# A change to a kernel

A Trainium2 kernel in raw Bass. Each change is traced through the code before it is run; then its result is given, and at the end why.

## The inputs

From the reference program:

~~~python
kernel_name = 'mk_metaformer_d1_conv_nhwc1024_r4_0f139f'
~~~

The reference program's inputs, by name, type and shape:

~~~text
x: float32 [8, 16, 16, 256]
L0_conv_Wq: float32 [256, 256]
L0_conv_bq: float32 [256]
L0_conv_Wk: float32 [256, 256]
L0_conv_bk: float32 [256]
L0_conv_Wv: float32 [256, 256]
L0_conv_bv: float32 [256]
L0_conv_Wo: float32 [256, 256]
L0_conv_bo: float32 [256]
L0_conv_sigma: float32 [1]
L0_ffn_wg: float32 [256, 8]
L0_ffn_w1: float32 [8, 256, 1024]
L0_ffn_w2: float32 [8, 1024, 256]
~~~

## The kernel

This version passes the check below. Parts that the changes do not touch are left out, as marked.

~~~python
import numpy as np
from contextlib import ExitStack
import concourse.bass as bass
from concourse import mybir
B, HH, WW, D = 8, 16, 16, 256
TB = HH * WW
N = B * TB
P = 128
DC = D // P
NT = N // P
E, F = 8, 1024
CAP = N // E
FC = F // P
EPS_C, EPS_T = 1e-6, 1e-5
COL_TOK, COL_GATE, COL_NMR, COL_RSTD = D, D + 1, D + 2, D + 3
RW = D + 4
VW = D + E
# ... lines 18 to 24 stand in the diff
    k = np.arange(P)
    kk = np.arange(TB)
    same_row = (p[:, None] // WW) == (k[None, :] // WW)
    dist_row = np.where(same_row, (p[:, None] % WW - k[None, :] % WW) ** 2, 0)
    same_col = (p[:, None] % WW) == (kk[None, :] % WW)
    dist_col = [np.where(same_col, ((t * P + p[:, None]) // WW - kk[None, :] // WW) ** 2, 0) for t in range(TB // P)]
    upper = k[:, None] <= k[None, :]
# ... lines 32 to 34 left out
    token = (np.arange(NT)[None, :] * P + p[:, None]).astype(np.int32)
    return np.ascontiguousarray(table), ident, np.ascontiguousarray(token)
TABLE_W = 3 * P + 3 * TB + 2 * E
def wait_apart(eng, sem, value, passed):
    wait(eng, sem, value)
    eng.sem_inc(passed, 1)
def wait(eng, sem, value):
    if isinstance(value, int) and value <= 0:
        return
    eng.wait_ge(sem, value)
class Chain:
    def __init__(self, eng, sem, start, steps):
        self.eng, self.sem, self.start, self.steps, self.n = eng, sem, start, steps, 0
# ... lines 48 to 50 left out
    def done(self, instruction=None):
        if instruction is not None:
# ... lines 53 to 56 left out
def build(nc, x, Wq, bq, Wk, bk, Wv, bv, Wo, bo, sigma, wg, w1, w2, tables_in, eye, tokens, slots, out):
    f32, f32r, f16, bf16, i32, u32 = mybir.dt.float32, mybir.dt.float32r, mybir.dt.float16, mybir.dt.bfloat16, mybir.dt.int32, mybir.dt.uint32
    ALU, ACT, AX = mybir.AluOpType, mybir.ActivationFunctionType, mybir.AxisListType
    ctx = ExitStack()
    with ctx:
        def sb(name, shape, dt=f32):
            return ctx.enter_context(nc.sbuf_tensor(name, shape, dt))
        def bank(name):
            return ctx.enter_context(nc.psum_tensor(name, [P, 512], f32))
        def sem(name):
            return ctx.enter_context(nc.semaphore(name))
# ... lines 68 to 73 left out
        token = sb("token", [P, NT], i32)
        upper = sb("upper", [P, P], bf16)
        ones = sb("ones", [P, P], bf16)
        w1_in_sb, w2_in_sb = sb("w1_in_sb", [P, DC, F]), sb("w2_in_sb", [P, FC, D])
        wq_sb, wk_sb, wv_sb, wo_sb = (w2_in_sb[:, DC * n:DC * (n + 1), :] for n in range(4))
# ... lines 79 to 81 left out
        bo_sb = sb("bo_sb", [P, D])
# ... lines 83 to 86 left out
        a_high, a_low = (sb(f"a_{n}", [P, DC, D], f32r) for n in ("high", "low"))
        woT = sb("woT", [P, DC, D])
        m_high, m_low = (sb(f"m_{n}", [P, DC, MW], f32r) for n in ("high", "low"))
# ... lines 90 to 92 left out
        obias = sb("obias", [P, D])
        scrap = sb("scrap", [P, 1])
        minus_half = sb("minus_half", [P, NT])
        sl_sb = sb("sl", [P, NT * RW])
        sl = sl_sb[:, :].rearrange("p (t r) -> p t r", t=NT)
        x_sb = sl_sb[:, 0:NT * D].rearrange("p (t d) -> p t d", t=NT)
# ... lines 99 to 101 left out
        xn = sb("xn", [P, 2, D])
        xb = [sb(f"xb{j}", [P, 2, D]) for j in range(2)]
        xT_high, xT_low = ([sb(f"xT_{n}{j}", [P, DC, TB], f32r) for j in range(2)] for n in ("high", "low"))
        qT_high, qT_low = (sb(f"qT_{n}", [P, DC, TB], f32r) for n in ("high", "low"))
        v_sb = [sb(f"v_sb{j}", [P, 2, VW]) for j in range(2)]
        x_logit = sb("x_logit", [P, 2, E])
        pre_logit = [sb(f"pre_logit{j}", [P, 2, E]) for j in range(2)]
        s_row, s_col = sb("s_row", [P, 2, P]), sb("s_col", [P, 2, TB])
        top, ntop = sb("top", [P, 2, 2]), sb("ntop", [P, 2, 2])
        e_row, e_col = sb("e_row", [P, 2, P]), sb("e_col", [P, 2, TB])
        esum, einv = sb("esum", [P, 4]), sb("einv", [P, 4])
# ... lines 113 to 118 stand in the diff
        ranked, rmax = sb("ranked", [P, 2, E]), sb("rmax", [P, 2])
        chosen = sb("chosen", [P, 2, E], bf16)
        both = sb("both", [P, E], bf16)
        before = [sb(f"before{j}", [P, E], bf16) for j in range(2)]
        gsum = sb("gsum", [P, 2])
        counted, loc, over, place_of = sb("counted", [P, 2, E]), sb("loc", [P, 2]), sb("over", [P, 2]), sb("place_of", [P, 2])
        slot = [sb(f"slot{j}", [P, 2], i32) for j in range(2)]
        empty = sb("empty", [P, RW])
        xs = [sb(f"xs{j}", [P, 2, D]) for j in range(2)]
        xg_high, xg_low = ([sb(f"xg_{n}{j}", [P, DC, CAP], f32r) for j in range(2)] for n in ("high", "low"))
        w1_high, w1_low = ([sb(f"w1_{n}{j}", [P, DC, F], f32r) for j in range(2)] for n in ("high", "low"))
        w2_high, w2_low = ([sb(f"w2_{n}{j}", [P, FC, D], f32r) for j in range(2)] for n in ("high", "low"))
        h_high, h_low = ([sb(f"h_{n}{j}", [P, FC, CAP], f32r) for j in range(2)] for n in ("high", "low"))
        y = [sb(f"y{j}", [P, 2, D]) for j in range(2)]
        goal = [sb(f"goal{j}", [P, 2], i32) for j in range(2)]
# ... lines 134 to 138 left out
        ps_xT, ps_q, ps_s, ps_pT = (halves(b[:, :]) for b in (bank_xT, bank_q, bank_s, bank_pT))
        ps_v, ps_o = two_banks("banks_v"), two_banks("banks_o")
        ps_count = bank_pT[:, 0:2 * E].rearrange("p (a b) -> p a b", a=2)
        ps_wgsum, ps_qbias, ps_obias = bank_pT[:, 0:E], bank_pT[:, E:E + DC], ps_o[:, 1, 0:D]
        ps_ow, ps_wo_wgc = ps_o[:, 0, 0:E], ps_o[:, 0, E:E + DC * E].rearrange("p (a b) -> p a b", a=DC)
        ps_h = [ps_xT, ps_q, ps_s, halves(ps_v[:, 0, :])]
        ps_y = [halves(ps_v[:, 1, :]), ps_pT]
        ps_gT = [halves(ps_o[:, j, :]) for j in range(2)]
        ps_y_last = [ps_gT[0][:, 0, :], ps_y[1][:, 1, :]]
        const_in, eye_in, weights_in, wv_in, small_in, wg_in, token_in = (sem(n) for n in (
            "const_in", "eye_in", "weights_in", "wv_in", "small_in", "wg_in", "token_in"))
        bq_in, rows_in = sem("bq_in"), sem("rows_in")
        x_in = [sem(f"x_in{j}") for j in range(len(X_GROUPS))]
        w1_in, w2_in = sem("w1_in"), sem("w2_in")
        w1_high_ready, w1_split, w2_high_ready, w2_split = (sem(n) for n in ("w1_high_ready", "w1_split", "w2_high_ready", "w2_split"))
        row_free, y_free = sem("row_free"), sem("y_free")
        slots_in = [sem(f"slots_in{j}") for j in range(2)]
        x2_stored = [sem(f"x2_stored{j}") for j in range(2)]
        row_sent = [sem(f"row_sent{j}") for j in range(2)]
        y_sent = [sem(f"y_sent{j}") for j in range(2)]
        slots_empty, empty_ready = sem("slots_empty"), sem("empty_ready")
        tables = sem("tables")
        setup_step = sem("setup_step")
        fold_a, fold_wo, fold_m = sem("fold_a"), sem("fold_wo"), sem("fold_m")
        qbias_made, wgsum_made, wo_wgc_made, obias_made = (sem(n) for n in ("qbias_made", "wgsum_made", "wo_wgc_made", "obias_made"))
        a_high_ready, a_ready, wo_ready, m_high_ready, m_ready, b_ready = (sem(n) for n in (
            "a_high_ready", "a_ready", "wo_ready", "m_high_ready", "m_ready", "b_ready"))
        wgc_ready, wo_wgc_ready, qbias_ready = sem("wgc_ready"), sem("wo_wgc_ready"), sem("qbias_ready")
        var_ready, rstd_ready, nmr_ready, std_ready = (sem(n) for n in ("var_ready", "rstd_ready", "nmr_ready", "std_ready"))
        xn_ready, xb_ready = sem("xn_ready"), sem("xb_ready")
        xT_made, xT_high_ready, xT_ready = sem("xT_made"), sem("xT_high_ready"), sem("xT_ready")
        q_made, q_high_ready, q_ready = sem("q_made"), sem("q_high_ready"), sem("q_ready")
# ... lines 171 to 175 left out
        o_made, x2_ready = sem("o_made"), sem("x2_ready")
        var2_ready, rstd2_ready = sem("var2_ready"), sem("rstd2_ready")
        shifted_ready, lexp_ready = sem("shifted_ready"), sem("lexp_ready")
        chosen_ready, count_made, count_read, slot_ready = (sem(n) for n in ("chosen_ready", "count_made", "count_read", "slot_ready"))
        token_ready = sem("token_ready")
        max_step = sem("max_step")
        attn_step, norm_step, place_step = sem("attn_step"), sem("norm_step"), sem("place_step")
        xs_ready, gT_made, gT_ready = sem("xs_ready"), sem("gT_made"), sem("gT_ready")
        xg_split, h_made, h_high_ready, h_split = sem("xg_split"), sem("h_made"), sem("h_high_ready"), sem("h_split")
# ... lines 185 to 190 left out
        out_view = out_rows.rearrange("(t p) d -> p t d", p=P)
        slots_view = slots.rearrange("(t p) r -> p t r", p=P)
        w1_view = w1.rearrange("e (c p) f -> e p c f", p=P)
        w2_view = w2.rearrange("e (c p) d -> e p c d", p=P)
        def matrix(w):
            return w.rearrange("(c p) d -> p c d", p=P)
        def pairs(eng, first, last, body):
            assert (last - first) % 2 == 1
            with eng.Fori(0, (last - first + 1) // 2) as turn:
                for step in range(2):
                    n = first + step
                    body(turn + n // 2, n % 2)
        def peeled(n, body, **how):
# ... lines 204 to 209 stand in the diff
            pairs(eng, 2, B - 3, body)
            peeled(B - 2, body, last_but_one=True)
            peeled(B - 1, body, last_but_one=True, last=True)
        @block.sync
        def _(sp):
# ... lines 215 to 222 stand in the diff
                sp.dma_start(wg_sb[:, :, :], wg.rearrange("(c p) e -> p c e", p=P)).then_inc(wg_in, 16)
                sp.dma_start(wv_sb, matrix(Wv)).then_inc(wv_in, 16)
                for columns, b in ((bv_sb, bv), (bo_cols, bo)):
                    sp.dma_start(columns[:, :], b.rearrange("(c p) -> p c", p=P)).then_inc(small_in, 16)
            sp.dma_start(table[:, :], tables_in).then_inc(const_in, 16)
            sp.dma_start(w1_in_sb[:, :, :], w1_view[0]).then_inc(w1_in, 16)
            for g in range(2, len(X_GROUPS)):
                load_x(g)
            sp.dma_start(token[:, :], tokens).then_inc(token_in, 16)
            sp.sem_inc(row_free, 4)
            sp.wait_ge(xT_made, 1)
            sp.wait_ge(empty_ready, 1)
            sp.dma_start(slots_view, empty[:, None, :].to_broadcast([P, NT, RW])).then_inc(slots_empty, 16)
            sp.wait_ge(m_ready, 1)
# ... lines 237 to 243 stand in the diff
                sp.sem_inc(row_free, 1)
            peeled(0, store_x2)
            sp.wait_ge(w1_split, 1)
            sp.dma_start(w1_in_sb[:, :, :], w1_view[1]).then_inc(w1_in, 16)
            pairs(sp, 1, B - 2, store_x2)
            peeled(B - 1, store_x2)
            def load_slots(k, j):
                wait(sp, slots_in[j], 16 * k)
                sp.dma_start(sl[:, bass.ds(4 * k + 2 * j, 2), :], slots_view[:, bass.ds(4 * k + 2 * j, 2), :]).then_inc(slots_in[j], 16)
            peeled(0, load_slots)
            peeled(1, load_slots)
# ... lines 255 to 259 left out
            sp.sem_inc(y_free, 2)
            def load_weights(k, j, w1_too=True):
# ... lines 262 to 268 left out
                sp.sem_inc(y_free, 1)
# ... lines 270 to 275 left out
        def _(pool):
            nc.gpsimd.memset(empty[:, :], 0.0).then_inc(token_ready, 1)
            pool.wait_ge(token_ready, 1)
            nc.gpsimd.memset(empty[:, COL_TOK:COL_TOK + 1].bitcast(i32), NOWHERE).then_inc(empty_ready, 1)
            nc.gpsimd.dma_start(sigma_sb[:, :], sigma[None, :].to_broadcast([P, 1])).then_inc(rows_in, 16)
            nc.gpsimd.dma_start(bo_sb[:, :], bo[None, :].to_broadcast([P, D])).then_inc(rows_in, 16)
            def first_rstd(g):
                a, b = X_GROUPS[g]
                pool.wait_ge(var_ready, g + 1)
                nc.gpsimd.tensor_tensor(rstd[:, a:b], var_eps[:, a:b], minus_half[:, a:b], ALU.pow).then_inc(rstd_ready, 1)
                pool.wait_ge(rstd_ready, g + 1)
                nc.gpsimd.tensor_tensor(nmr[:, a:b], minus_mean[:, a:b], rstd[:, a:b], ALU.mult).then_inc(nmr_ready, 1)
                nc.gpsimd.tensor_tensor(std[:, a:b], var_eps[:, a:b], rstd[:, a:b], ALU.mult).then_inc(std_ready, 1)
            for g in range(2):
                first_rstd(g)
            pool.wait_ge(w1_high_ready, DC)
            nc.gpsimd.tensor_tensor(w1_low[0][:, :, :], w1_in_sb[:, :, :], w1_high[0][:, :, :].bitcast(f32), ALU.subtract).then_inc(w1_split, 1)
            for g in range(2, 5):
                first_rstd(g)
# ... lines 295 to 307 stand in the diff
                nc.gpsimd.tensor_tensor(xb[j][:, :, :], x_sb[:, bass.ds(4 * k + 2 * j, 2), :],
                                        obias[:, None, :].to_broadcast([P, 2, D]), ALU.add).then_inc(xb_ready, 1)
                if second and not first:
                    first_rstd(5)
                pool.wait_ge(x_logit_ready, 2 * k + j + 1)
                nc.gpsimd.tensor_tensor(pre_logit[j][:, :, :], x_logit[:, :, :], ow[:, None, :].to_broadcast([P, 2, E]), ALU.add).then_inc(pre_ready, 1)
                if not second:
# ... lines 315 to 317 left out
            def split_w2(n, j):
                for part in range(2):
                    pool.wait_ge(w2_high_ready, 2 * n + part + 1)
                    half = slice(part * FC // 2, (part + 1) * FC // 2)
                    step = nc.gpsimd.tensor_tensor(w2_low[j][:, half, :], w2_in_sb[:, half, :], w2_high[j][:, half, :].bitcast(f32), ALU.subtract)
                step.then_inc(w2_split, 1)
            sweep(pool, batch)
            for n in (B - 2, B - 1):
# ... lines 326 to 328 left out
            for j in range(2):
                pool.wait_ge(x2_stored[j], 16 * (B // 2))
            def scatter_y(k, j, last=False):
                for c in range(2):
                    if last or c == 0:
                        wait_apart(pool, y_ready[j], k + 1 + c, pool_passed)
                    nc.gpsimd.indirect_dma_start(
                        out_rows, bass.IndirectOffsetOnAxis(ap=goal[j][:, c:c + 1].bitcast(u32), axis=0),
                        y[j][:, c, :], None, bounds_check=N - 1, oob_is_err=False).then_inc(y_sent[j], 16)
# ... lines 338 to 340 left out
            pairs(pool, 0, E - 3, expert)
            peeled(E - 2, expert)
            peeled(E - 1, scatter_y, last=True)
        @block.tensor
        def _(pe):
            def product(out_ap, lhs, rhs, columns, rows):
# ... lines 347 to 357 stand in the diff
                i = 2 * k + j
                pe.wait_ge(xn_ready, i + 1)
                wait(pe, xT_ready, i)
                for t in range(2):
                    for c in range(DC):
                        step = nc.tensor.transpose(ps_xT[:, c, t * P:(t + 1) * P], xn[:, t, c * P:(c + 1) * P], ident)
# ... lines 364 to 392 stand in the diff
                pe.wait_ge(prob_ready, i + 1)
                wait(pe, pT_ready, i)
                pe.wait_ge(count_read, i + 1)
                for t in range(2):
                    for c in range(2):
                        step = nc.tensor.transpose(ps_pT[:, c, t * P:(t + 1) * P], prob[:, t, c * P:(c + 1) * P], ident)
                step.then_inc(pT_made, 1)
            def attention_out(k, j, t):
# ... lines 401 to 405 left out
                for c in range(2):
                    step = nc.tensor.matmul(ps_o[:, t, 0:VW], pT[:, c, t * P:(t + 1) * P], v_sb[j][:, c, :], start=c == 0, stop=c == 1)
# ... lines 408 to 416 left out
            def batch(k, j, first=False, second=False, last_but_one=False, last=False):
                if not last:
# ... lines 419 to 430 left out
                if not last and not first:
# ... lines 432 to 434 left out
                if not second:
# ... lines 436 to 438 left out
            def fold_values():
                pe.wait_ge(wo_ready, 1)
                pe.wait_ge(wv_in, 16)
                for d in range(DC):
                    product(ps_v[:, d, 0:D], wv_sb, woT, chunk[d], whole)
                for d in range(DC):
                    step = product(ps_wo_wgc[:, d, :], wo_sb, wgc, chunk[d], whole)
                step.then_inc(wo_wgc_made, 1)
            def fold_value_logits():
                pe.wait_ge(wo_wgc_ready, 1)
                for d in range(DC):
                    step = product(ps_v[:, d, D:VW], wv_sb, wo_wgc, chunk[d], whole)
# ... lines 451 to 458 left out
            def keep_warm(n):
                for _ in range(n):
                    nc.tensor.matmul(ps_xT[:, 0, 0:P], ones_wide[:, :], ones_wide[:, :], start=True, stop=True)
            pe.wait_ge(tables, 1)
            keep_warm(WARM_UP)
            pe.wait_ge(weights_in, 32)
            for d in range(DC):
                step = product(ps_q[:, d, :], wq_sb, wk_sb, chunk[d], whole)
# ... lines 467 to 473 left out
            for c in range(DC):
                for m in range(DC):
                    step = nc.tensor.transpose(ps_s[:, m, c * P:(c + 1) * P], wo_sb[:, c, m * P:(m + 1) * P], ident)
            step.then_inc(fold_wo, 1)
            pe.wait_ge(bq_in, 16)
            pe.wait_ge(wgc_ready, 1)
            for d in range(DC):
                step = product(ps_qbias[:, d:d + 1], wk_sb, bq_sb[:, :].unsqueeze(2), chunk[d], whole)
            step.then_inc(qbias_made, 1)
            pe.wait_ge(a_ready, 1)
            peeled(0, query)
            fold_values()
            sweep(pe, batch)
            keep_warm(WARM_LAST)
            peeled(B - 1, transpose_prob)
            keep_warm(WARM_LAST)
            peeled(B - 1, attention_out, t=0)
            peeled(B - 2, counts)
            peeled(B - 1, attention_out, t=1)
            peeled(B - 1, counts)
            def gather_T(k, j):
                e = 2 * k + j
                pe.wait_ge(xs_ready, e + 1)
                for t in range(2):
                    for c in range(DC):
                        step = nc.tensor.transpose(ps_gT[j][:, c, t * P:(t + 1) * P], xs[j][:, t, c * P:(c + 1) * P], ident)
                step.then_inc(gT_made, 1)
# ... lines 501 to 514 stand in the diff
                pe.wait_ge(w2_split, e + 1)
# ... lines 516 to 524 stand in the diff
                hidden(*((k, 1) if j == 0 else (k + 1, 0)))
                if two_on:
                    gather_T(k + 1, j)
                expert_out(k, j)
            keep_warm(WARM_BETWEEN)
            peeled(0, gather_T)
            peeled(1, gather_T)
# ... lines 532 to 535 left out
            peeled(E - 1, expert_out, last=True)
        @block.scalar
        def _(act):
            act.dma_start(wq_sb, matrix(Wq)).then_inc(weights_in, 16)
            act.dma_start(wo_sb, matrix(Wo)).then_inc(eye_in, 16)
            act.dma_start(ident_sb[:, :], eye).then_inc(eye_in, 16)
            def normalised_x(k, j):
                i = 2 * k + j
                wait(act, xT_made, i)
                for t in range(2):
                    r = 4 * k + 2 * j + t
                    step = nc.scalar.activation(xn[:, t, :], x_sb[:, bass.ds(r, 1), :], ACT.Identity,
                                                scale=rstd[:, bass.ds(r, 1)], bias=nmr[:, bass.ds(r, 1)])
                step.then_inc(xn_ready, 1)
            act.wait_ge(tables, 1)
            nc.scalar.activation(scrap[:, :], ones_wide[:, 0:1], ACT.Exp)
            act.wait_ge(nmr_ready, 1)
            peeled(0, normalised_x)
            def transposed_x(k, j):
                act.wait_ge(xT_made, 2 * k + j + 1)
                nc.scalar.activation(xT_high[j][:, :, :], ps_xT, ACT.Copy).then_inc(xT_high_ready, 1)
            def query(k, j):
                i = 2 * k + j
                act.wait_ge(q_made, i + 1)
                for d in range(DC):
                    step = nc.scalar.activation(qT_high[:, d, :], ps_q[:, d, :], ACT.Identity, bias=qbias[:, d:d + 1])
                step.then_inc(q_high_ready, 1)
# ... lines 563 to 566 left out
            def exponentials(k, j):
                for t in range(2):
                    act.wait_ge(top_ready, 2 * (2 * k + j) + t + 1)
                    nc.scalar.activation(e_col[:, t, :], s_col[:, t, :], ACT.Exp, bias=ntop[:, t, 0:1], accum_out=esum[:, t:t + 1])
                    step = nc.scalar.activation(e_row[:, t, :], s_row[:, t, :], ACT.Exp, bias=ntop[:, t, 1:2], accum_out=esum[:, 2 + t:3 + t])
                step.then_inc(e_ready, 1)
            def values(k, j):
                act.wait_ge(v_made, 2 * k + j + 1)
                wait(act, pre_ready, 2 * k + j)
                nc.scalar.activation(v_sb[j][:, :, :], ps_v[:, :, 0:VW], ACT.Copy).then_inc(v_ready, 1)
                for t in range(2):
                    step = nc.scalar.activation(x_logit[:, t, :], ps_v[:, t, VW:MW], ACT.Copy, scale=std[:, bass.ds(4 * k + 2 * j + t, 1)])
                step.then_inc(x_logit_ready, 1)
            def gate_exp(k, j):
                i = 2 * k + j
# ... lines 582 to 588 stand in the diff
                if not last:
                    transposed_x(*after(k, j))
                if not last_but_one and not first:
                    act.wait_ge(nmr_ready, 4 if second else len(X_GROUPS))
                    normalised_x(k + 1, j)
                if first:
                    values_high()
# ... lines 596 to 601 left out
                if not last:
                    query(*after(k, j))
                if not second:
                    gate_exp(k - 1, j)
                values(k, j)
            def split_w(high, loaded, raw, ready, n, j):
                act.wait_ge(loaded, 16 * (n + 1))
                parts = raw.shape[1] // 2
                for part in range(2):
                    half = slice(part * parts, (part + 1) * parts)
                    nc.scalar.activation(high[j][:, half, :], raw[:, half, :], ACT.Copy).then_inc(ready, 1)
            def split_w1(n, j):
                split_w(w1_high, w1_in, w1_in_sb, w1_high_ready, n, j)
            def split_w2(n, j):
                split_w(w2_high, w2_in, w2_in_sb, w2_high_ready, n, j)
            act.wait_ge(fold_a, 1)
            nc.scalar.activation(a_high[:, :, :], ps_q, ACT.Copy).then_inc(a_high_ready, 1)
            peeled(0, transposed_x)
            act.wait_ge(fold_wo, 1)
            nc.scalar.activation(woT[:, :, :], ps_s, ACT.Copy).then_inc(wo_ready, 1)
# ... lines 622 to 625 left out
            def values_high():
                act.wait_ge(wgc_ready, 1)
                nc.scalar.activation(m_high[:, :, VW:MW], wgc[:, :, :], ACT.Copy)
                act.wait_ge(fold_m, 1)
                nc.scalar.activation(m_high[:, :, 0:VW], ps_v[:, :, 0:VW], ACT.Copy).then_inc(m_high_ready, 1)
            split_w1(0, 0)
            sweep(act, batch)
            peeled(B - 1, transposed_prob)
            peeled(B - 2, gate_exp)
            peeled(B - 1, gate_exp)
            split_w2(0, 0)
            def gathered_T(k, j):
                act.wait_ge(gT_made, 2 * k + j + 1)
                nc.scalar.activation(xg_high[j][:, :, :], ps_gT[j], ACT.Copy).then_inc(gT_ready, 1)
            def hidden(k, j, w2_next=None):
                e = 2 * k + j
                for q in range(FC // 2):
                    act.wait_ge(h_made, (FC // 2) * e + q + 1)
                    nc.scalar.activation(h_high[j][:, 2 * q:2 * q + 2, :], ps_h[q], ACT.Relu).then_inc(h_high_ready, 1)
# ... lines 645 to 659 left out
        def _(dve):
            setup = Chain(dve, setup_step, 0, None)
            nc.vector.memset(ones_wide[:, :], 1.0).then_inc(tables, 1)
            dve.sem_inc(count_read, 2)
            nc.vector.memset(minus_half[:, :], -0.5)
# ... lines 665 to 668 left out
            def first_norm(g):
                a, b = X_GROUPS[g]
                dve.wait_ge(x_in[g], 16)
                for i in range(a, b):
                    setup.mark(nc.vector.bn_stats(stats[:, i, :], x_sb[:, i, :]))
# ... lines 674 to 678 left out
                nc.vector.tensor_scalar(var_eps[:, a:b], mean_var[:, a:b, 1], EPS_C, None, ALU.add).then_inc(var_ready, 1)
            def low_part(low, exact, high):
                return nc.vector.tensor_tensor(low, exact, high.bitcast(f32), ALU.subtract)
            def x_low(k, j):
                dve.wait_ge(xT_high_ready, 2 * k + j + 1)
                low_part(xT_low[j][:, :, :], ps_xT, xT_high[j][:, :, :]).then_inc(xT_ready, 1)
            def query_low(k, j):
                dve.wait_ge(q_high_ready, 2 * k + j + 1)
                for d in range(DC):
                    step = nc.vector.scalar_tensor_tensor(qT_low[:, d, :], ps_q[:, d, :], qbias[:, d:d + 1],
                                                          qT_high[:, d, :].bitcast(f32), ALU.add, ALU.subtract)
                step.then_inc(q_ready, 1)
# ... lines 691 to 696 left out
            def masks():
# ... lines 698 to 705 left out
                setup.done(nc.vector.reciprocal(decay[:, 1:2], decay[:, 0:1]))
                setup.done(nc.vector.tensor_scalar(decay[:, 0:1], decay[:, 1:2], -0.5, None, ALU.mult))
                setup.mark(nc.vector.scalar_tensor_tensor(mask_row[:, :], dist_row, decay[:, 0:1], mask_row[:, :], ALU.mult, ALU.add))
                setup.mark(nc.vector.scalar_tensor_tensor(mask_col[:, :], dist_col, decay[:, 0:1], mask_col[:, :], ALU.mult, ALU.add))
# ... lines 710 to 712 left out
            setup.done(nc.vector.scalar_tensor_tensor(wgc[:, :, :], ps_wgsum.unsqueeze(1).to_broadcast([P, DC, E]), -1.0 / D,
                                                      wg_sb[:, :, :], ALU.mult, ALU.add))
            dve.sem_inc(wgc_ready, 1)
            dve.wait_ge(a_high_ready, 1)
            low_part(a_low[:, :, :], ps_q, a_high[:, :, :]).then_inc(a_ready, 1)
# ... lines 718 to 726 left out
            def values_low():
                dve.wait_ge(m_high_ready, 1)
                low_part(m_low[:, :, VW:MW], wgc[:, :, :], m_high[:, :, VW:MW])
                low_part(m_low[:, :, 0:VW], ps_v[:, :, 0:VW], m_high[:, :, 0:VW]).then_inc(m_ready, 1)
            setup.done()
            def bias_rows():
                dve.wait_ge(obias_made, 1)
                setup.mark(nc.vector.tensor_copy(ow[:, :], ps_ow))
                nc.vector.tensor_tensor(obias[:, :], ps_obias, bo_sb[:, :], ALU.add).then_inc(b_ready, 1)
            def maxima(k, j, between=None):
                start = 4 * (2 * k + j)
                def column(t):
                    nc.vector.tensor_tensor_reduce(
                        out=s_col[:, t, :], in0=ps_s[:, t, :], in1=mask_col[:, t * TB:(t + 1) * TB], scale=1.0,
                        scalar=-3e38, op0=ALU.add, op1=ALU.max, accum_out=top[:, t, 0:1]).then_inc(max_step, 1)
                def own_row(t):
                    nc.vector.tensor_tensor_reduce(
                        out=s_row[:, t, :], in0=ps_s[:, t, t * P:(t + 1) * P], in1=mask_row[:, :], scale=1.0,
                        scalar=-3e38, op0=ALU.add, op1=ALU.max, accum_out=top[:, t, 1:2]).then_inc(max_step, 1)
# ... lines 746 to 757 left out
            def sums(k, j):
                i = 2 * k + j
                dve.wait_ge(e_ready, i + 1)
                nc.vector.reciprocal(einv[:, :], esum[:, :]).then_inc(attn_step, 1)
            def probabilities(k, j):
# ... lines 763 to 767 left out
                for t in range(2):
                    own = prob[:, t, t * P:(t + 1) * P]
                    dve.wait_ge(attn_step, 3 * i + 2 + t)
                    step = nc.vector.scalar_tensor_tensor(own, e_row[:, t, :], einv[:, 2 + t:3 + t], own, ALU.mult, ALU.add)
                step.then_inc(prob_ready, 1)
            def wide(a):
                return a.unsqueeze(2).to_broadcast([P, 2, E])
            def residual(k, j):
# ... lines 776 to 783 stand in the diff
                i = 2 * k + j
                start = 9 * i
# ... lines 786 to 796 stand in the diff
                for t in range(2):
                    nc.vector.bn_aggr(mean_var2[:, t, :], stats2[:, t, :]).then_inc(norm_step, 1)
                dve.wait_ge(norm_step, start + 6)
                nc.vector.tensor_reduce(rmax[:, :], ranked[:, :, :], axis=AX.X, op=ALU.max).then_inc(norm_step, 1)
                dve.wait_ge(norm_step, start + 8)
                nc.vector.tensor_scalar(var_eps2[:, :], mean_var2[:, :, 1], EPS_T, None, ALU.add).then_inc(var2_ready, 1)
                dve.wait_ge(norm_step, start + 9)
                nc.vector.tensor_tensor(chosen[:, :, :], rank, wide(rmax[:, :]), ALU.is_equal).then_inc(chosen_ready, 1)
            def place(k, j):
                i = 2 * k + j
                start = 7 * i
                dve.wait_ge(count_made, i + 1)
                nc.vector.tensor_tensor(counted[:, :, :], ps_count, chosen[:, :, :], ALU.mult).then_inc(count_read, 1)
                nc.vector.tensor_tensor(both[:, :], chosen[:, 0, :], chosen[:, 1, :], ALU.add).then_inc(place_step, 1)
# ... lines 811 to 817 stand in the diff
                nc.vector.scalar_tensor_tensor(place_of[:, :], rmax[:, :], -float(CAP), loc[:, :], ALU.mult, ALU.add).then_inc(place_step, 1)
                nc.vector.tensor_tensor(before[1 - j][:, :], before[j][:, :], both[:, :], ALU.add).then_inc(place_step, 1)
# ... lines 820 to 828 stand in the diff
                maxima(k, j, between=None if second else residual)
                if first:
                    values_low()
                if first:
                    first_norm(3)
                    first_norm(4)
                    query_low(*after(k, j))
                elif second:
                    first_norm(5)
                else:
                    choose(k - 1, j)
                sums(k, j)
                if not first and not last:
                    query_low(*after(k, j))
                probabilities(k, j)
                if first:
                    bias_rows()
                if not second:
                    place(k - 1, j)
                    finish_rows(k - 1, j)
                elif not first:
                    dve.wait_ge(token_in, 16)
            def gathered(k, j):
                e = 2 * k + j
                dve.wait_ge(slots_in[j], 16 * (k + 1))
                for t in range(2):
                    r = 4 * k + 2 * j + t
                    step = nc.vector.tensor_scalar(xs[j][:, t, :], sl[:, bass.ds(r, 1), 0:D], sl[:, bass.ds(r, 1), COL_RSTD:COL_RSTD + 1],
                                                   sl[:, bass.ds(r, 1), COL_NMR:COL_NMR + 1], ALU.mult, ALU.add)
                step.then_inc(xs_ready, 1)
            def output_rows(k, j, last=False):
                e = 2 * k + j
                dve.wait_ge(y_free, e + 1)
                nc.vector.tensor_copy(goal[j][:, :], sl[:, bass.ds(4 * k + 2 * j, 2), COL_TOK].bitcast(i32)).then_inc(goal_ready, 1)
                for t in range(2):
                    if last or t == 0:
                        dve.wait_ge(y_made, e + 1 + t)
                    r = 4 * k + 2 * j + t
                    step = nc.vector.scalar_tensor_tensor(y[j][:, t, :], ps_y_last[t] if last else ps_y[j][:, t, :], sl[:, bass.ds(r, 1), COL_GATE:COL_GATE + 1],
                                                          sl[:, bass.ds(r, 1), 0:D], ALU.mult, ALU.add)
                    if last or t == 1:
                        step.then_inc(y_ready[j], 1)
            def split_w1(n, j):
                for c in range(DC):
                    dve.wait_ge(w1_high_ready, DC * n + c + 1)
                    step = nc.vector.tensor_tensor(w1_low[j][:, c, :], w1_in_sb[:, c, :], w1_high[j][:, c, :].bitcast(f32), ALU.subtract)
                step.then_inc(w1_split, 1)
            def gathered_low(k, j):
                dve.wait_ge(gT_ready, 2 * k + j + 1)
                nc.vector.tensor_tensor(xg_low[j][:, :, :], ps_gT[j], xg_high[j][:, :, :].bitcast(f32), ALU.subtract).then_inc(xg_split, 1)
            def hidden_low(k, j):
                e = 2 * k + j
                for q in range(FC // 2):
                    dve.wait_ge(h_high_ready, (FC // 2) * e + q + 1)
                    nc.vector.scalar_tensor_tensor(h_low[j][:, 2 * q:2 * q + 2, :], ps_h[q], 0.0,
                                                   h_high[j][:, 2 * q:2 * q + 2, :].bitcast(f32), ALU.max, ALU.subtract).then_inc(h_split, 1)
            def expert(k, j, two_on=True):
                if two_on:
                    gathered(k + 1, j)
                hidden_low(*((k, 1) if j == 0 else (k + 1, 0)))
                if two_on:
                    gathered_low(k + 1, j)
                    split_w1(2 * k + j + 2, j)
                output_rows(k, j)
            sweep(dve, batch)
            for n in (B - 2, B - 1):
                for part in (residual, choose, place, finish_rows):
                    peeled(n, part)
            split_w1(1, 1)
            for n in range(2):
                peeled(n, gathered)
            for n in range(2):
                peeled(n, gathered_low)
            peeled(0, hidden_low)
            pairs(dve, 0, E - 3, expert)
            peeled(E - 2, expert, two_on=False)
            peeled(E - 1, output_rows, last=True)
_INS = ["x", "L0_conv_Wq", "L0_conv_bq", "L0_conv_Wk", "L0_conv_bk", "L0_conv_Wv", "L0_conv_bv", "L0_conv_Wo",
        "L0_conv_bo", "L0_conv_sigma", "L0_ffn_wg", "L0_ffn_w1", "L0_ffn_w2"]
def kernel(**inputs):
# ... lines 909 to 912 left out
    table, ident, token = shape_constants()
    for name, a in [(n, inputs[n]) for n in _INS] + [("tables", table), ("eye", ident), ("tokens", token)]:
# ... lines 915 to 917 left out
    slots = nc.dram_tensor("slots", [N, RW], mybir.dt.float32, kind="Internal").ap()
    out = nc.dram_tensor("out_0", [B, HH, WW, D], mybir.dt.float32, kind="ExternalOutput").ap()
    build(nc, *args, slots, out)
    r = run_bass_kernel_spmd(nc, [arrays], core_ids=[0])
    return r.results[0]["out_0"]
~~~

## The check

Each version is built for the chip and then run in the instruction-level simulator with its race detector on. The run must end, and the outputs must be finite and agree with the reference within bounds. A version can fail by a data race, a semaphore race, a deadlock, NaN or inf, wrong values, a read of memory that it has not written, or a refusal by the build. The simulator fills memory that was never written with NaN and refuses most reads of bytes that still belong to an earlier tile. The race detector takes semaphore waits and drains, with what follows from them, as order. Queue order serves between TensorE's matmuls and transposes, except in the row-tile case below; on another engine it does not order a compute instruction's write after an earlier compute instruction's read, whatever the distance. It also counts as data races, when nothing orders them, two engines on one PSUM bank and 32-partition quadrant, reads included; two matmuls from different row tiles of one tiling mode into one bank and quadrant; and two Pool instructions in which different Q7 cores both read or both write the same 16 partitions, the cores being counted from each operand's start partition. A wait on an engine's compute instruction covers its earlier compute instructions. Most reads of SBUF or PSUM bytes last written under another tensor's name are refused, padding included.

## Change 1, to the kernel above

~~~diff
--- before.py
+++ after.py
@@ -18,7 +18,7 @@
 MW = D + 2 * E
 NOWHERE = 2 * N
 X_GROUPS = ((0, 2), (2, 4), (4, 6), (6, 8), (8, 12), (12, NT))
-WARM_UP, WARM_LAST, WARM_BETWEEN = 13, 4, 32
+WARM_UP, WARM_LAST, WARM_BETWEEN = 10, 4, 26
 OFF = -1e30
 def shape_constants():
     p = np.arange(P)
@@ -113,6 +113,7 @@
         prob = sb("prob", [P, 2, TB])
         pT = sb("pT", [P, 2, TB])
         row = [sb(f"row{j}", [P, 2, RW]) for j in range(2)]
+        row_last, slot_last = sb("row_last", [P, 2, RW]), sb("slot_last", [P, 2], i32)
         stats2, mean_var2 = sb("stats2", [P, 2, 6]), sb("mean_var2", [P, 2, 2])
         var_eps2 = sb("var_eps2", [P, 2])
         logit, lmax, shifted, lexp = sb("logit", [P, 2, E]), sb("lmax", [P, 2]), sb("shifted", [P, 2, E]), sb("lexp", [P, 2, E])
@@ -204,6 +205,10 @@
             body(n // 2, n % 2, **how)
         def after(k, j):
             return (k, 1) if j == 0 else (k + 1, 0)
+        def row_of(k, j):
+            return row_last if isinstance(k, int) and 2 * k + j == B - 1 else row[j]
+        def slot_of(k, j):
+            return slot_last if row_of(k, j) is row_last else slot[j]
         def sweep(eng, body):
             peeled(0, body, first=True, second=True)
             peeled(1, body, second=True)
@@ -215,8 +220,8 @@
             def load_x(g):
                 a, b = X_GROUPS[g]
                 sp.dma_start(x_sb[:, a:b, :], x_view[:, a:b, :]).then_inc(x_in[g], 16)
+            sp.dma_start(wk_sb, matrix(Wk)).then_inc(weights_in, 16)
             load_x(0)
-            sp.dma_start(wk_sb, matrix(Wk)).then_inc(weights_in, 16)
             load_x(1)
             with nc.allow_non_contiguous_dma(reason="bias columns of 128"):
                 sp.dma_start(bq_sb[:, :], bq.rearrange("(c p) -> p c", p=P)).then_inc(bq_in, 16)
@@ -237,7 +242,7 @@
             sp.dma_start(w2_in_sb[:, :, :], w2_view[0]).then_inc(w2_in, 16)
             def store_x2(k, j):
                 sp.wait_ge(x2_ready, 2 * k + j + 1)
-                sp.dma_start(out_view[:, bass.ds(4 * k + 2 * j, 2), :], row[j][:, :, 0:D]).then_inc(x2_stored[j], 16)
+                sp.dma_start(out_view[:, bass.ds(4 * k + 2 * j, 2), :], row_of(k, j)[:, :, 0:D]).then_inc(x2_stored[j], 16)
                 sp.wait_ge(x2_stored[j], 16 * (k + 1))
                 sp.sem_inc(row_free, 1)
                 sp.wait_ge(row_sent[j], 32 * (k + 1))
@@ -295,13 +300,13 @@
             pool.wait_ge(b_ready, 1)
             def rstd2(k, j):
                 pool.wait_ge(var2_ready, 2 * k + j + 1)
-                nc.gpsimd.tensor_tensor(row[j][:, :, COL_RSTD], var_eps2[:, :], minus_half[:, 0:2], ALU.pow).then_inc(rstd2_ready, 1)
+                nc.gpsimd.tensor_tensor(row_of(k, j)[:, :, COL_RSTD], var_eps2[:, :], minus_half[:, 0:2], ALU.pow).then_inc(rstd2_ready, 1)
             def scatter_rows(k, j):
                 wait_apart(pool, slot_ready, 2 * k + j + 1, pool_passed)
                 for t in range(2):
                     nc.gpsimd.indirect_dma_start(
-                        slots, bass.IndirectOffsetOnAxis(ap=slot[j][:, t:t + 1].bitcast(u32), axis=0),
-                        row[j][:, t, :], None, bounds_check=N - 1, oob_is_err=False).then_inc(row_sent[j], 16)
+                        slots, bass.IndirectOffsetOnAxis(ap=slot_of(k, j)[:, t:t + 1].bitcast(u32), axis=0),
+                        row_of(k, j)[:, t, :], None, bounds_check=N - 1, oob_is_err=False).then_inc(row_sent[j], 16)
             def batch(k, j, first=False, second=False, last_but_one=False, last=False):
                 if not second:
                     rstd2(k - 1, j)
@@ -347,11 +352,20 @@
                 for c in range(DC):
                     step = nc.tensor.matmul(out_ap, lhs[:, c, columns], rhs[:, c, rows], start=c == 0, stop=c == DC - 1)
                 return step
-            def three_passes(out_ap, stationary, moving, start, stop):
-                (a_h, a_l), (b_h, b_l) = stationary, moving
-                nc.tensor.matmul(out_ap, a_h, b_h, start=start, stop=False)
-                nc.tensor.matmul(out_ap, a_h, b_l, start=False, stop=False)
-                return nc.tensor.matmul(out_ap, a_l, b_h, start=False, stop=stop)
+            def three_passes(out_ap, stationary, moving, last="moving", before_last=None):
+                n = len(stationary)
+                for c in range(n):
+                    (a_h, a_l), (b_h, b_l) = stationary[c], moving[c]
+                    second = (a_h, b_l) if last == "stationary" else (a_l, b_h)
+                    nc.tensor.matmul(out_ap, a_h, b_h, start=c == 0, stop=False)
+                    nc.tensor.matmul(out_ap, *second, start=False, stop=False)
+                if before_last:
+                    before_last()
+                for c in range(n):
+                    (a_h, a_l), (b_h, b_l) = stationary[c], moving[c]
+                    third = (a_l, b_h) if last == "stationary" else (a_h, b_l)
+                    step = nc.tensor.matmul(out_ap, *third, start=False, stop=c == n - 1)
+                return step
             chunk = [slice(d * P, (d + 1) * P) for d in range(DC)]
             whole = slice(0, None)
             def transpose_x(k, j):
@@ -364,29 +378,28 @@
                 step.then_inc(xT_made, 1)
             def query(k, j):
                 i = 2 * k + j
-                pe.wait_ge(xT_ready, i + 1)
+                pe.wait_ge(xT_high_ready, i + 1)
                 wait(pe, q_ready, i)
                 for d in range(DC):
-                    for c in range(DC):
-                        step = three_passes(ps_q[:, d, :], (a_high[:, c, chunk[d]], a_low[:, c, chunk[d]]),
-                                            (xT_high[j][:, c, :], xT_low[j][:, c, :]), c == 0, c == DC - 1)
+                    step = three_passes(ps_q[:, d, :], [(a_high[:, c, chunk[d]], a_low[:, c, chunk[d]]) for c in range(DC)],
+                                        [(xT_high[j][:, c, :], xT_low[j][:, c, :]) for c in range(DC)],
+                                        before_last=(lambda: pe.wait_ge(xT_ready, i + 1)) if d == 0 else None)
                 step.then_inc(q_made, 1)
             def scores(k, j):
                 i = 2 * k + j
-                pe.wait_ge(q_ready, i + 1)
+                pe.wait_ge(q_high_ready, i + 1)
                 wait(pe, top_ready, 2 * i)
                 for t in range(2):
-                    for c in range(DC):
-                        step = three_passes(ps_s[:, t, :], (qT_high[:, c, chunk[t]], qT_low[:, c, chunk[t]]),
-                                            (xT_high[j][:, c, :], xT_low[j][:, c, :]), c == 0, c == DC - 1)
+                    step = three_passes(ps_s[:, t, :], [(qT_high[:, c, chunk[t]], qT_low[:, c, chunk[t]]) for c in range(DC)],
+                                        [(xT_high[j][:, c, :], xT_low[j][:, c, :]) for c in range(DC)], last="stationary",
+                                        before_last=(lambda: pe.wait_ge(q_ready, i + 1)) if t == 0 else None)
                 step.then_inc(s_made, 1)
             def values(k, j):
                 i = 2 * k + j
                 wait(pe, x_logit_ready, i)
                 for t in range(2):
-                    for c in range(DC):
-                        step = three_passes(ps_v[:, t, 0:MW], (xT_high[j][:, c, chunk[t]], xT_low[j][:, c, chunk[t]]),
-                                            (m_high[:, c, :], m_low[:, c, :]), c == 0, c == DC - 1)
+                    step = three_passes(ps_v[:, t, 0:MW], [(xT_high[j][:, c, chunk[t]], xT_low[j][:, c, chunk[t]]) for c in range(DC)],
+                                        [(m_high[:, c, :], m_low[:, c, :]) for c in range(DC)])
                 step.then_inc(v_made, 1)
             def transpose_prob(k, j):
                 i = 2 * k + j
@@ -501,14 +514,14 @@
             def hidden(k, j):
                 e = 2 * k + j
                 pe.wait_ge(w1_split, e + 1)
-                pe.wait_ge(xg_split, e + 1)
+                pe.wait_ge(gT_ready, e + 1)
                 for q in range(FC // 2):
                     wait(pe, h_split, (FC // 2) * (e - 1) + q + 1)
                     for u in range(2):
                         f = slice((2 * q + u) * P, (2 * q + u + 1) * P)
-                        for c in range(DC):
-                            step = three_passes(ps_h[q][:, u, :], (w1_high[j][:, c, f], w1_low[j][:, c, f]),
-                                                (xg_high[j][:, c, :], xg_low[j][:, c, :]), c == 0, c == DC - 1)
+                        step = three_passes(ps_h[q][:, u, :], [(w1_high[j][:, c, f], w1_low[j][:, c, f]) for c in range(DC)],
+                                            [(xg_high[j][:, c, :], xg_low[j][:, c, :]) for c in range(DC)],
+                                            before_last=(lambda: pe.wait_ge(xg_split, e + 1)) if q == u == 0 else None)
                     step.then_inc(h_made, 1)
             def expert_out(k, j, last=False):
                 e = 2 * k + j
@@ -516,9 +529,9 @@
                 pe.wait_ge(h_split, (FC // 2) * (e + 1))
                 for t in range(2):
                     own = slice(t * P, (t + 1) * P)
-                    for f in range(FC):
-                        step = three_passes(ps_y_last[t] if last else ps_y[j][:, t, :], (h_high[j][:, f, own], h_low[j][:, f, own]),
-                                            (w2_high[j][:, f, :], w2_low[j][:, f, :]), f == 0, f == FC - 1)
+                    step = three_passes(ps_y_last[t] if last else ps_y[j][:, t, :],
+                                        [(h_high[j][:, f, own], h_low[j][:, f, own]) for f in range(FC)],
+                                        [(w2_high[j][:, f, :], w2_low[j][:, f, :]) for f in range(FC)])
                     if last or t == 1:
                         step.then_inc(y_made, 1)
             def expert(k, j, two_on=True):
@@ -582,7 +595,7 @@
                 act.wait_ge(shifted_ready, i + 1)
                 act.wait_ge(rstd2_ready, i + 1)
                 for t in range(2):
-                    step = nc.scalar.activation(lexp[:, t, :], shifted[:, t, :], ACT.Exp, scale=row[j][:, t, COL_RSTD:COL_RSTD + 1],
+                    step = nc.scalar.activation(lexp[:, t, :], shifted[:, t, :], ACT.Exp, scale=row_of(k, j)[:, t, COL_RSTD:COL_RSTD + 1],
                                                 accum_out=gsum[:, t:t + 1])
                 step.then_inc(lexp_ready, 1)
             def batch(k, j, first=False, second=False, last_but_one=False, last=False):
@@ -776,8 +789,9 @@
                 i = 2 * k + j
                 dve.wait_ge(o_made, i + 1)
                 dve.wait_ge(xb_ready, i + 1)
-                dve.wait_ge(row_free, 2 * i + 2)
-                nc.vector.tensor_tensor(row[j][:, :, 0:D], ps_o[:, :, 0:D], xb[j][:, :, :], ALU.add).then_inc(x2_ready, 1)
+                if row_of(k, j) is not row_last:
+                    dve.wait_ge(row_free, 2 * i + 2)
+                nc.vector.tensor_tensor(row_of(k, j)[:, :, 0:D], ps_o[:, :, 0:D], xb[j][:, :, :], ALU.add).then_inc(x2_ready, 1)
                 dve.wait_ge(pre_ready, i + 1)
                 nc.vector.tensor_tensor(logit[:, :, :], ps_o[:, :, D:VW], pre_logit[j][:, :, :], ALU.add).then_inc(norm_step, 1)
             def choose(k, j):
@@ -786,11 +800,11 @@
                 dve.wait_ge(norm_step, start + 1)
                 nc.vector.tensor_reduce(lmax[:, :], logit[:, :, :], axis=AX.X, op=ALU.max).then_inc(norm_step, 1)
                 dve.wait_ge(x2_ready, i + 1)
-                nc.vector.bn_stats(stats2[:, 0, :], row[j][:, 0, 0:D]).then_inc(norm_step, 1)
+                nc.vector.bn_stats(stats2[:, 0, :], row_of(k, j)[:, 0, 0:D]).then_inc(norm_step, 1)
                 dve.wait_ge(norm_step, start + 2)
                 nc.vector.tensor_tensor(shifted[:, :, :], logit[:, :, :], wide(lmax[:, :]), ALU.subtract).then_inc(shifted_ready, 1)
-                nc.vector.bn_stats(stats2[:, 1, :], row[j][:, 1, 0:D]).then_inc(norm_step, 1)
-                nc.vector.tensor_copy(row[j][:, :, COL_TOK].bitcast(i32), token[:, bass.ds(4 * k + 2 * j, 2)]).then_inc(norm_step, 1)
+                nc.vector.bn_stats(stats2[:, 1, :], row_of(k, j)[:, 1, 0:D]).then_inc(norm_step, 1)
+                nc.vector.tensor_copy(row_of(k, j)[:, :, COL_TOK].bitcast(i32), token[:, bass.ds(4 * k + 2 * j, 2)]).then_inc(norm_step, 1)
                 dve.wait_ge(norm_step, start + 4)
                 dve.wait_ge(shifted_ready, i + 1)
                 nc.vector.scalar_tensor_tensor(ranked[:, :, :], shifted[:, :, :], 0.0, rank, ALU.is_equal, ALU.mult).then_inc(norm_step, 1)
@@ -811,7 +825,7 @@
                 dve.wait_ge(count_read, i + 3)
                 nc.vector.tensor_reduce(loc[:, :], counted[:, :, :], axis=AX.X, op=ALU.add).then_inc(place_step, 1)
                 dve.wait_ge(rstd2_ready, i + 1)
-                nc.vector.scalar_tensor_tensor(row[j][:, :, COL_NMR], mean_var2[:, :, 0], -1.0, row[j][:, :, COL_RSTD],
+                nc.vector.scalar_tensor_tensor(row_of(k, j)[:, :, COL_NMR], mean_var2[:, :, 0], -1.0, row_of(k, j)[:, :, COL_RSTD],
                                                ALU.mult, ALU.mult).then_inc(place_step, 1)
                 dve.wait_ge(place_step, start + 2)
                 nc.vector.tensor_scalar(over[:, :], loc[:, :], float(CAP), float(NOWHERE), ALU.is_gt, ALU.mult).then_inc(place_step, 1)
@@ -820,9 +834,9 @@
             def finish_rows(k, j):
                 i = 2 * k + j
                 dve.wait_ge(lexp_ready, i + 1)
-                nc.vector.reciprocal(row[j][:, :, COL_GATE], gsum[:, :]).then_inc(place_step, 1)
+                nc.vector.reciprocal(row_of(k, j)[:, :, COL_GATE], gsum[:, :]).then_inc(place_step, 1)
                 dve.wait_ge(place_step, 7 * i + 6)
-                nc.vector.scalar_tensor_tensor(slot[j][:, :], place_of[:, :], float(CAP * E - 1), over[:, :], ALU.add, ALU.add).then_inc(slot_ready, 1)
+                nc.vector.scalar_tensor_tensor(slot_of(k, j)[:, :], place_of[:, :], float(CAP * E - 1), over[:, :], ALU.add, ALU.add).then_inc(slot_ready, 1)
             def batch(k, j, first=False, second=False, last_but_one=False, last=False):
                 if not last:
                     x_low(*after(k, j))
~~~

### Trace

1. The diff, in order.
 - `WARM_UP` 13→10 and `WARM_BETWEEN` 32→26: fewer `keep_warm` matmuls into `ps_xT[:, 0, 0:P]`.
 - New SBUF tensors `row_last` [128,2,260] f32 (2080 B) and `slot_last` [128,2] i32 (8 B).
 - `row_of` and `slot_of` pick them when `k` is an int and `2*k+j == 7`.
 - SP: `wk_sb` is loaded before `load_x(0)`. Semaphores `weights_in`, `x_in[0]`.
 - `store_x2`, `rstd2`, `scatter_rows`, `gate_exp`, `residual`, `choose`, `place` and `finish_rows` use the new names.
 - `three_passes` takes lists, runs two products per chunk, an optional wait, then the third product.
 - `query`, `scores` and `hidden` start on `xT_high_ready`, `q_high_ready` and `gT_ready`. The low-part waits move to `before_last`.
 - `values` and `expert_out` only change matmul order.
 - `residual` drops `dve.wait_ge(row_free, 2 * i + 2)` for batch 7.

2. Warm-up and load order. `keep_warm` touches no semaphore. `pe.wait_ge(weights_in, 32)` needs both 16s, from ACT's `wq_sb` and SP's `wk_sb`, in either order. Each `x_in[g]` has one DMA. Both hunks close.

3. Space. The printed tensors include 3×32768 for w1, w2 and h, 16384 for the raw weights, and 16640 for `sl`. With xT and xg at 8192 each and the rest, they come to 201892 B including the new 2088 B. The left-out declarations hold at least the table, 1168×2 = 2336 B. The masks, `ident_sb`, `ones_wide`, `stats` and small tensors are likely around 4700 B more. That gives about 208,900 B against about 212,800 B. The total is close but appears to fit; the exact declarations are left out.

4. Does `three_passes` compute the same sum? With `last="moving"`: (h,h) and (l,h) for each c, then (h,l). With `last="stationary"`: (h,h) and (h,l), then (l,h). All three products occur for every chunk. `start` is true only on the first matmul of c=0, and `stop` only on the final matmul. Groups for d=0 and d=1 in one bank run one after the other, so `start` of d=1 clears bits of a finished group. By the Trainium skill's PSUM page that clears bits and not data. The sum closes.

5. `query`, i=0: `peeled(0, query)` follows `pe.wait_ge(a_ready, 1)`, so `a_low` exists and `ps_q` has been read by ACT and DVE. The first products read `xT_high[0]`, covered by `xT_high_ready` ≥ 1. `xT_low[0]` is read only after `xT_ready` ≥ 1. At i=4, `wait(pe, q_ready, 4)` frees `ps_q` from `query_low(3)`. Group d=1 follows the same PE wait. The lambda is called inside the same call, so `i` is right.

6. `scores`: the second product reads `xT_low`; was it awaited? `query(i)` passed `xT_ready` i+1 earlier on PE. `qT_low` comes after `q_ready` i+1. The bank `ps_s` needs both halves of `maxima(i-1)` finished; `wait(pe, top_ready, 2 * i)` stands. Its increments are in left-out lines, but `exponentials` shows two per batch, each gating `ntop`, which derives from `top`. At i=0 the ACT read of `ps_s` for `woT` is covered by `pe.wait_ge(wo_ready, 1)` in `fold_values`. These close.

7. `values(i)` reads `xT_low[j]` in its second product; PE has already passed `xT_ready` i+1 in `query(i)`. The `m_ready` wait is in left-out lines and is not altered.

8. `hidden(0)`: the `h_split` waits for e=0 have values −3 to 0 and vanish. Are the `ps_h` banks free without the early `xg_split`? `xT_ready` 8 and `q_ready` 8 were passed by PE. `transpose_prob(7)` waited `prob_ready` 8, after `maxima(7)` on DVE. ACT's reads of `ps_v` in `values(7)` precede its `gT_ready` 1 instruction, so that wait covers them. For e=3, `h_split` ≥ 8+q+1 frees each bank. `gather_T(e+2)` rewrites `ps_gT[j]` after PE passed `xg_split` e+1 in `hidden(e)`. Closed.

9. Bytes of `row_last`: columns 0:256 come from `residual`, COL_TOK from `choose`, COL_RSTD from `rstd2`, COL_NMR from `place` and COL_GATE from `finish_rows`. All 260 are written before `slot_ready` 8 lets `scatter_rows(3, 1)` read them. `slot_last` is written by the `slot_ready` instruction itself. In Fori bodies `k` is not an int, so `row[j]` is used, and those bodies stop at batch 5. SP's `pairs(sp, 1, B - 2, store_x2)` stops at 6, with `peeled(B - 1, ...)` for 7. The names agree on every engine.

10. What did the dropped `row_free` wait order besides the bytes of `row[1]`? `sp.sem_inc(row_free, 4)` starts at 4. Each `store_x2` adds 1 after `x2_stored[j]` and 1 after `sp.wait_ge(row_sent[j], 32 * (k + 1))`.
 - After batch 4: 4+10 = 14. After batch 5: 16.
 - `residual(6)` waits 14: batch 4's scatter has been seen by SP.
 - `residual(7)` formerly waited 16: SP had passed `row_sent[1]` ≥ 96 for batch 5.
 Only after that could `slot_ready` 8 come and `scatter_rows(3, 1)` add its own 32 to `row_sent[1]`.

11. Now `residual(7)` waits on `o_made` 8, `xb_ready` 8 and `pre_ready` 8, from PE and Pool. Do they reach SP's `row_sent[1]` ≥ 96 by another path? The latest SP event DVE has seen is `row_free` 14, which precedes batch 5's second increment. Later steps wait on `rstd2_ready`, `count_made`, `lexp_ready` and `slot_ready`, none of which comes from SP. Pool's printed waits before the scatter show no `row_sent` wait; lines 315-317 and 326-328 are left out and undecided. On the printed lines the path is gone.

12. By hand for `row_sent[1]`: batches 1 and 3 give 64. Batch 5's two DMAs add 16 each towards 96, and batch 7's two DMAs can now be issued before SP has passed 96. The value 96 can be reached with 64 plus increments of batch 7, while batch 5's DMAs are still short. The Trainium skill's DMA page warns of exactly this: two DMAs in flight sharing one semaphore can satisfy a wait for the earlier one, and placing both on the same queue is no substitute for the wait. Pool queue order therefore does not help.

13. Could this be harmless? Data-wise, after batch 5 no one rewrites `row[1]` or `slot[1]`, and the final wait of 128 needs all increments. The semaphore wait itself is still ambiguous. The same code shows care elsewhere: `load_slots` waits `slots_in[j]` at 16*k before another DMA on that semaphore, and each `x_in[g]` is separate. `x2_stored[1]` stays ordered, because SP waits on it itself.

14. Other orders with the wait removed: `over`, `place_of` and `gsum` of batch 6 are covered by DVE's own `norm_step` waits and by `shifted_ready` 8. No wait was added that lacks its increments, so no deadlock appears.

15. Weighing: no data race, wrong value or missing write was found. Space is tight but probably enough. The one standing fault is SP's batch 5 wait on `row_sent[1]` ≥ 96, no longer ordered before batch 7's increments. It is an ordering fault whatever the timing, so the forecast is a semaphore race; the reservation is the unseen Pool lines.

Verdict before the run: it fails with a semaphore race (chance of passing: 23 in 100).

### Result

The version failed with a semaphore race.

~~~text
SemaphoreRace: Pool (I-391) increments semaphore 128:row_sent1 from 96 to 112 and is not ordered after SP (I-109)'s wait for it >= 96, which can be met by Pool (I-371) (incremented it to 80), Pool (I-374) (incremented it to 96) and also by Pool (I-374) (incremented it to 96) and this update: on hardware the wait may pass after either.
~~~

## Trying a fix

Steps 10 to 12 found it: Pool's I-391 is batch 7's scatter; I-371 and I-374 are batch 5's. The scatter can again be made to follow SP's `row_sent[1]` wait for 96. Waiting for `row_free` 16 before `slot_last` supplies this, while `residual` keeps its early start.

~~~diff
--- before.py
+++ after.py
@@ -837,4 +837,6 @@
                 nc.vector.reciprocal(row_of(k, j)[:, :, COL_GATE], gsum[:, :]).then_inc(place_step, 1)
                 dve.wait_ge(place_step, 7 * i + 6)
+                if row_of(k, j) is row_last:
+                    dve.wait_ge(row_free, 2 * i + 2)
                 nc.vector.scalar_tensor_tensor(slot_of(k, j)[:, :], place_of[:, :], float(CAP * E - 1), over[:, :], ALU.add, ALU.add).then_inc(slot_ready, 1)
             def batch(k, j, first=False, second=False, last_but_one=False, last=False):
~~~

SP raises `row_free` to 16 only after its wait for 96, and `slot_ready` 8, which releases batch 7's scatter, now follows that count on DVE. Batch 5's store and scatter need nothing from `finish_rows` of batch 7, so no cycle arises. SP's later increments, 17 to 20, follow the counted ones in its own queue. No memory or semaphore is added. A fault elsewhere, hidden by this first message, is the main risk. Chance of passing: 88 in 100.

The patched version passed the check.

The pass confirms that `dve.wait_ge(row_free, 2 * i + 2)`, moved ahead of `slot_last`, cures the semaphore race and exposes no second fault; the patched version was not run on a chip. `residual` keeps its early start, but the write of `slot_last` and the DVE work queued behind it, `split_w1(1, 1)` first, now also follow SP's count. A wait on Pool in `scatter_rows` would leave DVE free; it is untested.

## Why change 1 failed

For a wait for at least a count, an increment that the wait does not count is safe if it is ordered after the wait, or after the increments that the wait counts. Batch 7's first scatter had neither order in the failing version. The old wait in `residual` had supplied the first kind, by way of SP's second `sp.sem_inc(row_free, 1)` for batch 5.

On a chip SP's wait could pass early in the failing version, but the printed code shows no harm. It would only bring `row_free` to 16, for which no printed line of that version waits any longer; `row[1]` and `slot[1]` are not rewritten after batch 5; and the slot loads follow SP's later wait for 128, which needs every increment. Not run on a chip.

The trace in hindsight. Steps 10 to 12 decided it, and they hold. Step 3 rested on left-out declarations; the kernel was built, so space is settled. Step 11 left the unseen Pool lines open; the message settles that they give no order. Step 6 leaned on the left-out `top_ready` increments. Step 13's doubt about harm stands, as far as the printed lines go. The early starts on the high parts, closed in steps 5, 6 and 8, stay in the patched version, which passed.

To carry over. When a buffer is made private so that a free-slot wait can be dropped, check whether that wait also kept a later DMA's increment behind an earlier wait on the same completion semaphore; if it did, keep that order at a later point, ahead of the DMA's issue, or order the later increment after the increments that the wait counts, or give the private buffer its own semaphore too.
